# A change to a kernel

A Trainium2 kernel in raw Bass. Each change is traced through the code before it is run; then its result is given, and at the end why.

## The inputs

The reference program's inputs, by name, type and shape:

~~~text
x: float32 [128, 32, 512]
cond_128: float32 [128, 128]
L0_cond_W0: float32 [128, 128]
L0_cond_b0: float32 [128]
L0_cond_W1: float32 [128, 128]
L0_cond_b1: float32 [128]
L0_cond_W2: float32 [128, 8]
L0_cond_b2: float32 [8]
L0_cond_weight: float32 [8, 32, 32, 1]
L0_cond_bias_k: float32 [8, 32]
L0_ffn_W_base: float32 [512, 512]
L0_ffn_b_base: float32 [512]
L0_ffn_A_w: float32 [16, 512]
L0_ffn_B_w: float32 [512, 16]
L0_ffn_router_w: float32 [8, 512]
L0_ffn_cores: float32 [8, 16, 16]
~~~

## The kernel

This version passes the check below. Parts that the changes do not touch are left out, as marked.

~~~python
from contextlib import ExitStack
import concourse.bass as bass
from concourse import mybir
F32 = mybir.dt.float32
F32R = mybir.dt.float32r
ALU = mybir.AluOpType
ACT = mybir.ActivationFunctionType
AX_X = mybir.AxisListType.X
P = 128
WARM = {"start": 8, "condT": 2, "h1": 3, "h2": 1}
def adaln_ffn(nc, x, cond, W0, b0, W1, b1, W2, b2, weight, bias_k, W_base, b_base, A_w, B_w,
              router_w, cores, out):
    BATCH, CH, D = x.shape
    KC = W2.shape[1]
    O = W_base.shape[0]
    E, R, _ = cores.shape
    SPT = P // CH
    TILES = BATCH * CH // P
    PAIRS = TILES // 2
    LAST = TILES - 1
    DC = D // P
    OH = O // 2
    OB = O // P
    SM = R + E
    COLS = (OH + SM, OH)
    SCALING = 2.0
    KO = KC * CH
    KCH = KO // P
    SK = SPT * KC
    assert E * R == P and O == DC * P and D % P == 0 and KO % P == 0 and TILES % 8 == 0 and BATCH == P
    assert DC == SPT and CH == 32
    HIGH, MIDDLE, LOW, BIAS = 0, 32, 64, 96
    NBIAS = 5
    XBUFS = 8
    OBUFS = 8
    RBUFS = 8
    TBUFS = 4
    UBUFS = 6
    ABUFS = 4
    EARLY = 2
    LOW_DVE = 3
    S0 = 4
    LATE = TILES - 2
# ... lines 44 to 46 left out
    with ExitStack() as ctx:
        def sb(name, shape, dt=F32):
            return ctx.enter_context(nc.sbuf_tensor(name, shape, dt))
        def ps(name, shape):
            return ctx.enter_context(nc.psum_tensor(name, shape, F32))
        def sem(name):
            return ctx.enter_context(nc.semaphore(name))
        ident = sb("ident", [P, P])
        one = sb("one", [P, 1])
        gelu_one = sb("gelu_one", [P, 1])
        exp_one = sb("exp_one", [P, 1])
        ones_row = sb("ones_row", [1, P])
        cond_sb = sb("cond_sb", [P, P])
        condT = sb("condT", [P, P])
        W0_sb = sb("W0_sb", [P, P])
        W1_sb = sb("W1_sb", [P, P])
        W2_sb = sb("W2_sb", [P, KC])
        b0_col = sb("b0_col", [P, 1])
        b1_col = sb("b1_col", [P, 1])
        b2_row = sb("b2_row", [1, KC])
        h1T = sb("h1T", [P, P])
        h2T = sb("h2T", [P, P])
        cnmax = sb("cnmax", [P, 1])
# ... lines 70 to 80 left out
        attm = sb("attm", [SK, TILES])
        kwn = sb("kwn", [P, KCH, CH])
        kw4 = sb("kw4", [P, KCH, SPT, CH])
        kwrep = sb("kwrep", [P, KC, CH])
        kbrep = sb("kbrep", [SK, CH])
        kbblk = sb("kbblk", [SK, SPT, CH])
# ... lines 87 to 91 left out
        aggb_col = sb("aggb_col", [P, TILES])
# ... lines 93 to 97 left out
        cores_sb = sb("cores_sb", [P, R])
        WT_h = sb("WT_h", [P, DC, 2, COLS[0]], F32R)
        WT_l = sb("WT_l", [P, DC, 2, COLS[0]], F32R)
        wsum_s = sb("wsum_s", [P, SM])
# ... lines 102 to 104 left out
        wsum_a = sb("wsum_a", [SM, 1])
# ... lines 106 to 124 left out
        zT_l = sb("zT_l", [P, 2 * P], F32R)
        tail_s = sb("tail_s", [P, 2, 2, P], F32R)
        out_sb = sb("out_sb", [P, OBUFS, O])
        banks = ps("banks", [P, 7, 512])
        pz = ps("pz", [P, 512])
        R1, U0 = 4, 5
        xT_bank = (U0 + 1, 1)
        def xT_ps_of(t):
            return banks[:, xT_bank[t]].rearrange("p (c n) -> p c n", c=DC)
        w_banks = [banks[:, c] for c in range(OB)]
        arT = banks[:, R1, 0:DC * SM]
        kwrep_ps = banks[:, R1, 0:KO]
        attcol_ps = banks[:, R1, 0:TILES * KC]
        bwT = banks[0:2 * R, 3]
        wsumT = banks[0:OB, 2, 0:P]
        attm_ps = pz[0:SK, 0:TILES]
        aggb_col_ps = pz[:, P:P + TILES]
        aggb_row_ps = pz[0:TILES, 2 * P:3 * P]
        wsum_bc = pz[:, 3 * P:3 * P + SM]
        zT_ps_t = pz[:, 0:2 * P]
        mT_ps_t = pz[0:BIAS, 2 * P:4 * P]
        def u_no(t, h):
            if t >= LATE:
                return 2 * LATE + 1 + (t - LATE) + 2 * h
            return 2 * t + h + 1
        def u_bank(t, h):
            if t == 1:
                return h
            if t >= LATE:
                return U0 + (t - LATE + h) % 2
            return U0 + h
        def r1_bank(t):
            return {27: U0, 29: U0 + 1, 31: U0}.get(t, R1)
        halves = ((26, 0), (27, 0), (26, 1), (27, 1), (28, 1), (28, 0), (29, 0), (29, 1), (30, 0), (31, 0))
        HALVED = halves[0][0]
        def half_no(t, h):
            return halves.index((t, h)) + 1
        def u_ps_of(t, h):
            return banks[:, u_bank(t, h), 0:COLS[h]]
        ld_cond, ld_w0, ld_w1, ld_w2 = sem("ld_cond"), sem("ld_w0"), sem("ld_w1"), sem("ld_w2")
        ld_b0, ld_b1, ld_b2, ld_kw, ld_kb = sem("ld_b0"), sem("ld_b1"), sem("ld_b2"), sem("ld_kw"), sem("ld_kb")
        ld_ar, ld_bw, ld_bb = sem("ld_ar"), sem("ld_bw"), sem("ld_bb")
        ld_wb = [sem(f"ld_wb{c}") for c in range(OB)]
        ld_cores = sem("ld_cores")
        ld_x = [sem(f"ld_x{j}") for j in range(XBUFS)]
        ld_r = [sem(f"ld_r{j}") for j in range(RBUFS // 2)]
        stored = [sem(f"stored{j}") for j in range(OBUFS)]
        rows_back, tail_rows = sem("rows_back"), sem("tail_rows")
        one_set, ones_set, zeros_set, w0_h_ok = sem("one_set"), sem("ones_set"), sem("zeros_set"), sem("w0_h_ok")
        masks_ok, sel4_ok, sel_ok, kw4_ok = sem("masks_ok"), sem("sel4_ok"), sem("sel_ok"), sem("kw4_ok")
        kwrep_ps_ok, kwrep_ok, kbblk_ok = sem("kwrep_ps_ok"), sem("kwrep_ok"), sem("kbblk_ok")
        ident_ok, tail_s_set = sem("ident_ok"), sem("tail_s_set")
        condT_ps, condT_ok = sem("condT_ps"), sem("condT_ok")
        h1_ps, h1_ok, h2_ps, h2_ok = sem("h1_ps"), sem("h1_ok"), sem("h2_ps"), sem("h2_ok")
        clog_ps, cnmax_ok, cexp_ok = sem("clog_ps"), sem("cnmax_ok"), sem("cexp_ok")
        crinv_ok, att_t_ok, att_s_ok = sem("crinv_ok"), sem("att_t_ok"), sem("att_s_ok")
        attcol_ps_ok, attcol_ok, attm_ps_ok, attm_ok = (
            sem("attcol_ps_ok"), sem("attcol_ok"), sem("attm_ps_ok"), sem("attm_ok"))
        term_ok, half_ok, quarter_ok, mixed_ok = sem("term_ok"), sem("half_ok"), sem("quarter_ok"), sem("mixed_ok")
        ablk_ok, ah_ok, al_ok = sem("ablk_ok"), sem("ah_ok"), sem("al_ok")
        aggb_ps, aggb_hl_ok, aggb_col_ok = sem("aggb_ps"), sem("aggb_hl_ok"), sem("aggb_col_ok")
        arT_ps, arT_h_ok, arT_l_ok = sem("arT_ps"), sem("arT_h_ok"), sem("arT_l_ok")
        wT_ps, wT_h_ok, wT_l_ok = sem("wT_ps"), sem("wT_h_ok"), sem("wT_l_ok")
        wsum_d_ok, wsum_act_ok, wsum_a_ok, wsum_bc_ps, wsum_ps = (
            sem("wsum_d_ok"), sem("wsum_act_ok"), sem("wsum_a_ok"), sem("wsum_bc_ps"), sem("wsum_ps"))
        wsum_h_ok, wsum_l_ok, wsum_s_ok, sbias_ok, sbias_p_ok = (
            sem("wsum_h_ok"), sem("wsum_l_ok"), sem("wsum_s_ok"), sem("sbias_ok"), sem("sbias_p_ok"))
        bb_h_ok, bb_l_ok = sem("bb_h_ok"), sem("bb_l_ok")
        bwT_ps, bwT_h_ok, bwT_l_ok = sem("bwT_ps"), sem("bwT_h_ok"), sem("bwT_l_ok")
        core_h_ok, core_l_ok = sem("core_h_ok"), sem("core_l_ok")
        xT_ps, xT_ok, xT_h_ok, xT_ld_ok, xT_lp_ok = (
            sem("xT_ps"), sem("xT_ok"), sem("xT_h_ok"), sem("xT_ld_ok"), sem("xT_lp_ok"))
# ... lines 197 to 204 left out
        def wait_past(eng, semaphore, n):
            if n > 0:
                eng.wait_ge(semaphore, n)
        def wait_low_x(eng, t):
            if t < LOW_DVE:
                eng.wait_ge(xT_ld_ok, t + 2)
            else:
                eng.wait_ge(xT_lp_ok, t - LOW_DVE + 1)
        @block.sync
        def _(sp):
            def load_wb(c):
                sp.dma_start(Wb_sb[:, c, :], W_base[c * P:(c + 1) * P, :]).then_inc(ld_wb[c], 16)
            def load_x(t):
                sp.dma_start(x_sb[:, t % XBUFS, :], x_t[t]).then_inc(ld_x[t % XBUFS], 16)
            def load_r(j):
                t, slot = 2 * j + EARLY, 2 * j % RBUFS * SPT
                wait_past(sp, xT_ok, 2 * j + 2 - RBUFS)
                for q in range(DC):
                    sp.dma_start(x_re[q * CH:(q + 1) * CH, slot:slot + 2 * SPT],
                                 x_q[q][:, t * SPT:(t + 2) * SPT]).then_inc(ld_r[j % (RBUFS // 2)], 16)
            sp.dma_start(cond_sb[:], cond).then_inc(ld_cond, 16)
            sp.dma_start(W0_sb[:], W0).then_inc(ld_w0, 16)
            sp.dma_start(W1_sb[:], W1).then_inc(ld_w1, 16)
            sp.dma_start(ar_sb[0:R, :], A_w).then_inc(ld_ar, 16)
            sp.dma_start(ar_sb[R:SM, :], router_w).then_inc(ld_ar, 16)
            load_wb(0)
            load_wb(1)
            load_x(0)
            load_wb(2)
            load_wb(3)
            load_x(1)
            for j in range(RBUFS // 2):
                load_r(j)
            sp.wait_ge(aggb_hl_ok, 2)
            for r, part in enumerate((0, 1, 0)):
                sp.dma_start(bias_rows[BIAS + r:BIAS + r + 1, :],
                             aggb_hl[:, part, :].bitcast(F32)).then_inc(rows_back, 16)
            sp.wait_ge(zeros_set, 1)
            sp.wait_ge(bb_l_ok, 1)
            sp.dma_start(tail_w[BIAS + 3:BIAS + NBIAS, :].bitcast(F32),
# ... lines 245 to 256 left out
            for t in range(TILES):
                if t < HALVED:
                    sp.wait_ge(final_ok, t + 1)
                elif t < LATE:
                    sp.wait_ge(final_half_ok, max(half_no(t, 0), half_no(t, 1)))
                else:
                    sp.wait_ge(final_half_ok, half_no(t, 0))
# ... lines 264 to 273 left out
            for j in range(OBUFS):
                sp.wait_ge(stored[j], 16 * (TILES // OBUFS + (1 if j == LAST % OBUFS else 0)))
        @block.gpsimd
        def _(pool):
            def low_x(t):
                pool.wait_ge(xT_h_ok, t + 1)
                pool.tensor_tensor(xT_l[:, t % TBUFS], xT[:, t % 2], xT_h[:, t % TBUFS].bitcast(F32),
                                   ALU.subtract).then_inc(xT_lp_ok, 1)
            def mixing_terms(p):
                flat = term[:].rearrange("p n k o -> p n (k o)")
# ... lines 284 to 296 left out
            def mixing_blocks(p):
                pool.wait_ge(mixed_ok, p + 1)
                wait_past(pool, al_ok, p)
                pool.tensor_tensor(ablk[:], term[:, :, 0:1, :].to_broadcast([P, 2, SPT, CH]),
                                   bmask[:].unsqueeze(1).unsqueeze(3).to_broadcast([P, 2, SPT, CH]),
                                   ALU.mult).then_inc(ablk_ok, 1)
            def mixing_matrices(p):
                mixing_terms(p)
                mixing_blocks(p)
            def low_matrices(p):
                pool.wait_ge(ah_ok, p + 1)
                pool.tensor_tensor(A_l[:, p % ABUFS].rearrange("p n t -> p (n t)"),
                                   ablk[:].rearrange("p n s o -> p (n s o)"),
                                   A_h[:, p % ABUFS].rearrange("p n t -> p (n t)").bitcast(F32),
                                   ALU.subtract).then_inc(al_ok, 1)
            def bias_rows_of(p):
                if p == 0:
                    pool.wait_ge(rows_back, 16 * 3)
                wait_past(pool, tail_ps, 2 * p - 2)
                pool.tensor_copy(tail_s[BIAS:BIAS + 3, p % 2].rearrange("p n t -> p (n t)"),
                                 bias_rows[BIAS:BIAS + 3, p * 2 * P:(p + 1) * 2 * P]).then_inc(brow_ok, 1)
            pool.memset(ident[:], 0.0).then_inc(ident_ok, 1)
            pool.wait_ge(ident_ok, 1)
            pool.affine_select(out=ident[:], in_=ident[:], compare_op=ALU.not_equal, fill=1.0, base=0,
                               pattern=[[-1, P]], channel_multiplier=1).then_inc(ident_ok, 1)
            pool.dma_start(kwn[:], weight.rearrange("(c k) o i one -> (k o) c (i one)", c=KCH)).then_inc(ld_kw, 16)
            pool.dma_start(kbrep[:], bias_k.unsqueeze(0).to_broadcast([SPT, KC, CH])).then_inc(ld_kb, 16)
            pool.dma_start(bb_row[:], b_base.unsqueeze(0)).then_inc(ld_bb, 16)
            pool.memset(core_h[:].bitcast(F32), 0.0)
            pool.memset(core_hl[:].bitcast(F32), 0.0)
            pool.memset(tail_w[:].bitcast(F32), 0.0).then_inc(zeros_set, 1)
            pool.wait_ge(zeros_set, 1)
            pool.memset(tail_s[BIAS:P].bitcast(F32), 1.0).then_inc(tail_s_set, 1)
            pool.wait_ge(tail_s_set, 1)
            pool.wait_ge(ld_kw, 16)
            pool.tensor_copy(kw4[:], kwn[:].unsqueeze(2).to_broadcast([P, KCH, SPT, CH])).then_inc(kw4_ok, 1)
            pool.wait_ge(kw4_ok, 1)
            pool.wait_ge(ld_kb, 16)
            pool.wait_ge(masks_ok, 3)
            pool.tensor_tensor(kbblk[:], kbrep[:].unsqueeze(1).to_broadcast([SK, SPT, CH]),
                               skmask[:].unsqueeze(2).to_broadcast([SK, SPT, CH]), ALU.mult).then_inc(kbblk_ok, 1)
            pool.wait_ge(kbblk_ok, 1)
            pool.wait_ge(ld_bb, 16)
            pool.tensor_copy(bb_hl[0:1, 0, :], bb_row[:]).then_inc(bb_h_ok, 1)
            pool.wait_ge(bb_h_ok, 1)
            pool.tensor_tensor(bb_hl[0:1, 1, :], bb_row[:], bb_hl[0:1, 0, :].bitcast(F32),
                               ALU.subtract).then_inc(bb_l_ok, 1)
            pool.wait_ge(bb_l_ok, 1)
            for n in range(2):
                pool.dma_start(Bw_sb[:, :, n, :], B_w.rearrange("(c p) r -> p c r", p=P)).then_inc(ld_bw, 16)
            pool.dma_start(cores_sb[:], cores.rearrange("e r q -> (e r) q")).then_inc(ld_cores, 16)
            pool.wait_ge(kwrep_ok, 1)
            pool.wait_ge(attcol_ok, 1)
            mixing_matrices(0)
            low_matrices(0)
            pool.wait_ge(al_ok, 1)
            mixing_terms(1)
            pool.wait_ge(mixed_ok, 2)
            low_x(3)
            pool.wait_ge(xT_lp_ok, 1)
            mixing_blocks(1)
            pool.wait_ge(ablk_ok, 2)
            low_x(4)
            pool.wait_ge(xT_lp_ok, 2)
            low_matrices(1)
            pool.wait_ge(al_ok, 2)
            low_x(5)
            pool.wait_ge(xT_lp_ok, 3)
            bias_rows_of(0)
            pool.wait_ge(brow_ok, 1)
            pool.wait_ge(wsum_s_ok, 1)
            pool.wait_ge(aggb_col_ok, 1)
            pool.tensor_tensor(sbias[:, S0:TILES], aggb_col[:, S0:TILES].unsqueeze(2).to_broadcast([P, TILES - S0, SM]),
                               wsum_s[:].unsqueeze(1).to_broadcast([P, TILES - S0, SM]), ALU.mult).then_inc(sbias_p_ok, 1)
            pool.wait_ge(sbias_p_ok, 1)
            for p in range(2, PAIRS):
                pool.wait_ge(brow_ok, p - 1)
                mixing_matrices(p)
                if p < PAIRS - 1:
                    pool.wait_ge(ablk_ok, p + 1)
                    low_x(2 * p + 2)
                    pool.wait_ge(xT_lp_ok, 2 * p)
                    low_matrices(p)
                    pool.wait_ge(al_ok, p + 1)
                    low_x(2 * p + 3)
                    pool.wait_ge(xT_lp_ok, 2 * p + 1)
                else:
                    low_matrices(p)
# ... lines 385 to 389 left out
        def _(pe):
            def product(t, h, c0=0, c1=DC):
                if c0 > 0:
                    pass
                elif t == 0:
                    pe.wait_ge(wT_l_ok, DC // 2 * (h + 1))
                    if h == 0:
                        pe.wait_ge(arT_l_ok, 1)
                elif t == 2:
                    pe.wait_ge(u_l_ok, u_no(0, h))
                elif t >= LATE:
                    if h == 0:
                        pe.wait_ge(u_l_ok, u_no(LATE - 1, t - LATE))
                    elif t == LATE:
                        pe.wait_ge(u_l_ok, u_no(LAST, 0))
                    else:
                        pe.wait_ge(final_half_ok, half_no(27, 1))
                elif t > 2:
                    pe.wait_ge(u_l_ok, u_no(t - 1, h))
                if c0 == 0 and h == 0 and t > 0:
                    wait_low_x(pe, t)
                for c in range(c0, c1):
                    if t == 0 and h == 0:
                        pe.wait_ge(xT_ld_ok, c // (DC // 2) + 1)
                    for n, (a, w) in enumerate(((xT_h, WT_h), (xT_h, WT_l), (xT_l, WT_h))):
                        last = pe.matmul(u_ps_of(t, h), a[:, t % TBUFS, c, :], w[:, c, h, 0:COLS[h]],
                                         start=(c == 0 and n == 0), stop=(c == DC - 1 and n == 2))
                if c1 == DC:
                    last.then_inc(u_ps, 1)
            def mix(t, h, bank):
                pe.wait_ge(u_l_ok, u_no(t, h))
                pe.wait_ge(al_ok, t // 2 + 1)
                a, n = t // 2 % ABUFS, t % 2
                for m, (left, right) in enumerate(((A_h, u_h), (A_h, u_l), (A_l, u_h))):
                    last = pe.matmul(banks[:, bank, 0:COLS[h]], left[:, a, n, :], right[:, t % UBUFS, h, 0:COLS[h]],
                                     start=(m == 0), stop=(m == 2))
                return last
            def mix_first(t):
                if t < 2:
                    pe.wait_ge(u_l_ok, u_no(1, t))
                elif t == 2:
                    pe.wait_ge(wsum_l_ok, 1)
                elif t == 3:
                    pe.wait_ge(bwT_l_ok, 1)
                if t >= LATE:
                    pe.wait_ge(final_half_ok, half_no(t - 4, 0))
                else:
                    wait_past(pe, final_ok, t - 3)
                mix(t, 0, t % 4).then_inc(mix_ps, 1)
# ... lines 439 to 454 left out
            def z_transposes(p):
                wait_past(pe, mT_l_ok, p)
                for n in range(2):
                    pe.wait_ge(z_ok, 2 * p + n + 1)
                    pe.transpose(zT_ps_t[:, n * P:(n + 1) * P], z[:, n].rearrange("p e r -> p (e r)"),
                                 ident[:]).then_inc(zT_ps, 1)
            def core_pair(p):
                if p == 0:
                    pe.wait_ge(core_l_ok, 1)
                pe.wait_ge(zT_l_ok, p + 1)
                pe.matmul(mT_ps_t, core_hl[:], zT_h[:], start=True, stop=False)
                pe.matmul(mT_ps_t, core_h[:], zT_l[:], start=False, stop=True).then_inc(mT_ps, 1)
            def tail(t):
                if t == 0:
                    pe.wait_ge(tail_rows, 64)
                    pe.wait_ge(bwT_l_ok, 1)
                pe.wait_ge(brow_ok, t // 2 + 1)
                pe.wait_ge(mT_l_ok, t // 2 + 1)
                for h, bank in enumerate((t % 4, r1_bank(t))):
                    last = pe.matmul(banks[:, bank, 0:OH], tail_s[:, t // 2 % 2, t % 2, :],
                                     tail_w[:, h * OH:(h + 1) * OH], start=False, stop=True, skip_group_check=True)
                    if t == LAST and h == 0:
                        last.then_inc(tail_ps, 1)
                last.then_inc(tail_ps, 1)
            def keep_busy(n):
                for _ in range(n):
                    pe.transpose(banks[:, U0, 0:P], ident[:], ident[:])
            def transposes_w(c):
                pe.wait_ge(ld_wb[c], 16)
                for k in range(DC):
                    last = pe.transpose(w_banks[c][:, k * P:(k + 1) * P],
                                        Wb_sb[:, c].rearrange("p (d k) -> p k d", k=DC)[:, k, :], ident[:])
                last.then_inc(wT_ps, 1)
            def transposes_x(t):
                pe.wait_ge(ld_x[t], 16)
                if t == 1:
                    pe.wait_ge(wT_l_ok, 2)
                for k in range(DC):
                    last = pe.transpose(xT_ps_of(t)[:, k, :], x_sb[:, t].rearrange("p (d k) -> p k d", k=DC)[:, k, :],
                                        ident[:])
                last.then_inc(xT_ps, 1)
            pe.wait_ge(ident_ok, 2)
            keep_busy(WARM["start"])
            pe.wait_ge(ld_cond, 16)
            pe.transpose(pz[:, 0:P], cond_sb[:], ident[:]).then_inc(condT_ps, 1)
            keep_busy(WARM["condT"])
            pe.wait_ge(ld_w0, 16)
            pe.wait_ge(condT_ok, 1)
            pe.matmul(pz[:, P:2 * P], W0_sb[:], condT[:], start=True, stop=True).then_inc(h1_ps, 1)
            keep_busy(WARM["h1"])
            pe.wait_ge(ld_w1, 16)
            pe.wait_ge(h1_ok, 1)
            pe.matmul(pz[:, 0:P], W1_sb[:], h1T[:], start=True, stop=True).then_inc(h2_ps, 1)
            keep_busy(WARM["h2"])
            transposes_w(0)
            transposes_w(1)
            pe.wait_ge(ld_w2, 16)
            pe.wait_ge(ld_b2, 16)
            pe.wait_ge(ones_set, 1)
            pe.wait_ge(h2_ok, 1)
            pe.matmul(pz[:, P:P + KC], h2T[:], W2_sb[:], start=True, stop=False)
            pe.matmul(pz[:, P:P + KC], ones_row[:], b2_row[:], start=False, stop=True).then_inc(clog_ps, 1)
            pe.wait_ge(ld_ar, 32)
            for k in range(DC):
                last = pe.transpose(arT[:, k * SM:(k + 1) * SM],
                                    ar_sb[:].rearrange("p (d k) -> p k d", k=DC)[:, k, :], ident[0:SM, 0:SM])
            last.then_inc(arT_ps, 1)
            transposes_x(0)
            pe.wait_ge(kw4_ok, 1)
            pe.wait_ge(arT_l_ok, 1)
            for c in range(KCH):
                last = pe.transpose(kwrep_ps[:, c * P:(c + 1) * P], kw4[:, c].rearrange("p s i -> p (s i)"), ident[:])
            last.then_inc(kwrep_ps_ok, 1)
            transposes_w(2)
            pe.wait_ge(cexp_ok, 1)
            pe.wait_ge(wsum_a_ok, 1)
            pe.matmul(wsum_bc, wsum_a[:].to_broadcast([SM, P]), ident[0:SM, 0:SM],
                      start=True, stop=True).then_inc(wsum_bc_ps, 1)
            product(0, 0)
            pe.wait_ge(sel_ok, 1)
            pe.wait_ge(kwrep_ok, 1)
            pe.wait_ge(att_t_ok, 1)
            pe.matmul(attcol_ps, sel[:].rearrange("p s i -> p (s i)"), att_t[:].rearrange("p t k -> p (t k)"),
                      start=True, stop=True).then_inc(attcol_ps_ok, 1)
            transposes_w(3)
            transposes_x(1)
            product(0, 1)
            pe.wait_ge(wsum_s_ok, 1)
            pe.wait_ge(att_s_ok, 1)
            pe.matmul(attm_ps, att_s[:].rearrange("p s k -> p (s k)"), tmask[:],
                      start=True, stop=True).then_inc(attm_ps_ok, 1)
            product(1, 0)
            pe.wait_ge(attm_ok, 1)
            pe.wait_ge(kbblk_ok, 1)
            pe.matmul(aggb_col_ps, kbblk[:].rearrange("p s o -> p (s o)"), attm[:], start=True, stop=True)
            pe.matmul(aggb_row_ps, attm[:], kbblk[:].rearrange("p s o -> p (s o)"),
                      start=True, stop=True).then_inc(aggb_ps, 1)
            product(1, 1)
            product(2, 0)
            mix_first(0)
            mix_first(1)
            product(2, 1)
            pe.wait_ge(ld_bw, 32)
            for c in range(OB):
                last = pe.transpose(bwT[:, c * P:(c + 1) * P],
                                    Bw_sb[:, c].rearrange("p n r -> p (n r)"), ident[:])
            last.then_inc(bwT_ps, 1)
            pe.wait_ge(wsum_d_ok, 1)
            pe.wait_ge(wsum_act_ok, 3)
            pe.transpose(wsumT, wsum_col[:], ident[:]).then_inc(wsum_ps, 1)
            product(3, 0)
            product(3, 1)
# ... lines 567 to 607 left out
        def _(act):
            def high_x(t):
                if t < EARLY:
                    act.wait_ge(xT_ps, t + 1)
                else:
                    act.wait_ge(xT_ok, t - EARLY + 1)
                if t >= TBUFS:
                    act.wait_ge(u_ps, u_no(t - TBUFS, 1))
                act.activation(xT_h[:, t % TBUFS], xT_ps_of(t) if t < EARLY else xT[:, t % 2],
                               ACT.Copy).then_inc(xT_h_ok, 1)
            def high_u(t, h):
                act.wait_ge(u_ps, u_no(t, h))
                wait_past(act, tail_ps, t - UBUFS + 1)
                act.activation(u_h[:, t % UBUFS, h, 0:COLS[h]], u_ps_of(t, h), ACT.Copy).then_inc(u_h_ok, 1)
            def high_matrices(p):
                act.wait_ge(ablk_ok, p + 1)
                wait_past(act, tail_ps, 2 * (p - ABUFS) + 2)
                act.activation(A_h[:, p % ABUFS].rearrange("p n t -> p (n t)"),
                               ablk[:].rearrange("p n s o -> p (n s o)"), ACT.Copy).then_inc(ah_ok, 1)
            def exps(t):
                p, n = t // 2, t % 2
                act.wait_ge(nmax_ok, p + 1)
                act.activation(eprob[:, n], small[:, n, R:SM], ACT.Exp, bias=nmax[:, n:n + 1],
                               accum_out=esum[:, n:n + 1]).then_inc(eprob_ok, 1)
            def high_zT(p):
                act.wait_ge(zT_ps, 2 * p + 2)
                act.activation(zT_h[:], zT_ps_t, ACT.Copy).then_inc(zT_h_ok, 1)
            def high_mT(p):
                act.wait_ge(mT_ps, p + 1)
                wait_past(act, tail_ps, 2 * p - 2)
                act.activation(tail_s[0:BIAS, p % 2].rearrange("p n t -> p (n t)"), mT_ps_t,
                               ACT.Copy).then_inc(mT_h_ok, 1)
            def high_w(c):
                act.wait_ge(wT_ps, c + 1)
                cols = slice(c % 2 * P, (c % 2 + 1) * P)
                act.activation(WT_h[:, :, c // 2, cols], w_banks[c].rearrange("p (k o) -> p k o", k=DC),
                               ACT.Copy).then_inc(wT_h_ok, 1)
            def sum_w(c):
                act.wait_ge(ld_wb[c], 16)
                act.activation(scrap[:, c % 2], Wb_sb[:, c, :], ACT.Copy,
                               accum_out=wsum_col[:, c:c + 1]).then_inc(wsum_act_ok, 1)
            def final_second(t):
                act.wait_ge(tail_ps, t + 2 if t == LAST else t + 1)
                act.wait_ge(stored[t % OBUFS], 16 * (t // OBUFS))
                act.activation(out_sb[:, t % OBUFS, OH:O], banks[:, r1_bank(t), 0:OH],
                               ACT.Copy).then_inc(final_act_ok, 1)
            act.dma_start(b0_col[:], b0.unsqueeze(1)).then_inc(ld_b0, 16)
            act.dma_start(b1_col[:], b1.unsqueeze(1)).then_inc(ld_b1, 16)
            act.dma_start(W2_sb[:], W2).then_inc(ld_w2, 16)
            act.dma_start(b2_row[:], b2.unsqueeze(0)).then_inc(ld_b2, 16)
            act.wait_ge(one_set, 1)
            act.activation(gelu_one[:], one[:], ACT.Gelu)
            act.wait_ge(ld_b0, 16)
            act.wait_ge(h1_ps, 1)
            act.activation(h1T[:], pz[:, P:2 * P], ACT.Gelu, bias=b0_col[:, 0:1]).then_inc(h1_ok, 1)
            act.wait_ge(ld_b1, 16)
            act.wait_ge(h2_ps, 1)
            act.activation(h2T[:], pz[:, 0:P], ACT.Gelu, bias=b1_col[:, 0:1]).then_inc(h2_ok, 1)
            act.activation(exp_one[:], one[:], ACT.Exp)
            high_w(1)
            act.wait_ge(arT_ps, 1)
            act.activation(WT_h[:, :, 0, OH:OH + SM], arT.rearrange("p (c s) -> p c s", c=DC),
                           ACT.Copy).then_inc(arT_h_ok, 1)
            act.wait_ge(cnmax_ok, 1)
            act.activation(cexp[:], pz[:, P:P + KC], ACT.Exp, bias=cnmax[:, 0:1],
                           accum_out=csum[:, 0:1]).then_inc(cexp_ok, 1)
            high_x(0)
            act.wait_ge(kwrep_ps_ok, 1)
            act.activation(kwrep[:].rearrange("p k o -> p (k o)"), kwrep_ps, ACT.Copy).then_inc(kwrep_ok, 1)
            high_w(2)
            sum_w(1)
            high_u(0, 0)
            act.wait_ge(attcol_ps_ok, 1)
            act.activation(attcol[:].rearrange("p t k -> p (t k)"), attcol_ps, ACT.Copy).then_inc(attcol_ok, 1)
            high_w(3)
            high_x(1)
            high_u(0, 1)
            act.wait_ge(attm_ps_ok, 1)
            act.activation(attm[:], attm_ps, ACT.Copy).then_inc(attm_ok, 1)
            sum_w(2)
            high_x(2)
            high_u(1, 0)
            high_matrices(0)
            sum_w(3)
            high_u(1, 1)
            high_x(3)
            high_u(2, 0)
            act.wait_ge(ld_cores, 16)
            act.wait_ge(zeros_set, 1)
            for core in (core_h, core_hl):
                act.activation(core[:].rearrange("p (n c) -> p n c", n=3)[:, :, 0:R],
                               cores_sb[:].unsqueeze(1).to_broadcast([P, 3, R]), ACT.Copy).then_inc(core_h_ok, 1)
            exps(0)
            exps(1)
# ... lines 702 to 708 left out
            act.wait_ge(wsum_ps, 1)
            act.activation(wsum_hl[:, 0, :], wsumT, ACT.Copy).then_inc(wsum_h_ok, 1)
            high_matrices(1)
            high_u(3, 1)
# ... lines 713 to 745 left out
        def _(dve):
            def low(out_, whole, high):
                return dve.tensor_tensor(out_, whole, high.bitcast(F32), ALU.subtract)
            def transpose_x(t):
                j, slot = (t - EARLY) // 2, (t - EARLY) % RBUFS * SPT
                dve.wait_ge(ld_r[j % (RBUFS // 2)], 16 * DC * (j // (RBUFS // 2) + 1))
                if t >= EARLY + 2:
                    dve.wait_ge(xT_h_ok, t - 1)
                    wait_low_x(dve, t - 2)
                dve.transpose(xT[:, t % 2].rearrange("p c (s i) -> p c s i", s=SPT),
                              x_re[:, slot:slot + SPT].rearrange("p s (d c) -> p c s d", c=DC)).then_inc(xT_ok, 1)
            def low_x(t):
                dve.wait_ge(xT_h_ok, t + 1)
                if t == 0:
                    for c in (0, DC // 2):
                        low(xT_l[:, t, c:c + DC // 2], xT_ps_of(t)[:, c:c + DC // 2],
                            xT_h[:, t, c:c + DC // 2]).then_inc(xT_ld_ok, 1)
                else:
                    low(xT_l[:, t], xT_ps_of(t) if t < EARLY else xT[:, t % 2], xT_h[:, t]).then_inc(xT_ld_ok, 1)
            def low_u(t, h):
                dve.wait_ge(u_h_ok, u_no(t, h))
                low(u_l[:, t % UBUFS, h, 0:COLS[h]], u_ps_of(t, h), u_h[:, t % UBUFS, h, 0:COLS[h]]).then_inc(u_l_ok, 1)
            def small_columns(p):
                wait_past(dve, z_ok, 2 * p)
                dve.wait_ge(mix_ps, 2 * p + 2)
                if p == 0:
                    dve.wait_ge(sbias_ok, 1)
                elif p == S0 // 2:
                    dve.wait_ge(sbias_p_ok, 1)
                b = 2 * p % 4
                dve.tensor_tensor(small[:], banks[:, b:b + 2, OH:OH + SM], sbias[:, 2 * p:2 * p + 2, :],
                                  ALU.add).then_inc(small_ok, 1)
                dve.wait_ge(small_ok, p + 1)
                dve.tensor_reduce(nmax[:], small[:, :, R:SM], AX_X, ALU.max, negate=True).then_inc(nmax_ok, 1)
            def routed(p):
                dve.wait_ge(eprob_ok, 2 * p + 2)
                dve.reciprocal(rinv[:], esum[:]).then_inc(rinv_ok, 1)
                wait_past(dve, zT_ps, 2 * p)
                dve.wait_ge(rinv_ok, p + 1)
                for n in range(2):
                    dve.scalar_tensor_tensor(out=z[:, n], in0=small[:, n, 0:R].unsqueeze(1).to_broadcast([P, E, R]),
                                             scalar=rinv[:, n:n + 1],
                                             in1=eprob[:, n].unsqueeze(2).to_broadcast([P, E, R]),
                                             op0=ALU.mult, op1=ALU.mult).then_inc(z_ok, 1)
            def low_zT(p):
                dve.wait_ge(zT_h_ok, p + 1)
                low(zT_l[:], zT_ps_t, zT_h[:]).then_inc(zT_l_ok, 1)
            def low_mT(p):
                dve.wait_ge(mT_h_ok, p + 1)
                rows = tail_s[MIDDLE:MIDDLE + R, p % 2].rearrange("p n t -> p (n t)")
                low(rows, mT_ps_t[MIDDLE:MIDDLE + R, :], rows).then_inc(mT_l_ok, 1)
            def final(t):
                dve.wait_ge(ld_x[t % XBUFS], 16 * (t // XBUFS + 1))
                wait_past(dve, stored[t % OBUFS], 16 * (t // OBUFS))
                dve.wait_ge(tail_ps, t + 1)
                dve.tensor_tensor(out_sb[:, t % OBUFS, :].rearrange("p (h o) -> p h o", h=2),
                                  banks[:, t % 4:r1_bank(t) + 1:r1_bank(t) - t % 4, 0:OH],
                                  x_sb[:, t % XBUFS, :].rearrange("p (h o) -> p h o", h=2),
                                  ALU.add).then_inc(final_ok, 1)
            def final_half(t, h):
                dve.wait_ge(ld_x[t % XBUFS], 16 * (t // XBUFS + 1))
                dve.wait_ge(stored[t % OBUFS], 16 * (t // OBUFS))
                dve.wait_ge(tail_ps, t + 1)
                cols = slice(h * OH, (h + 1) * OH)
                dve.tensor_tensor(out_sb[:, t % OBUFS, cols], banks[:, (t % 4, r1_bank(t))[h], 0:OH],
                                  x_sb[:, t % XBUFS, cols], ALU.add).then_inc(final_half_ok, 1)
            def low_w(c):
                if c == 0:
                    dve.wait_ge(w0_h_ok, 1)
                else:
                    dve.wait_ge(wT_h_ok, c)
                cols = slice(c % 2 * P, (c % 2 + 1) * P)
                low(WT_l[:, :, c // 2, cols], w_banks[c].rearrange("p (k o) -> p k o", k=DC),
                    WT_h[:, :, c // 2, cols]).then_inc(wT_l_ok, 1)
            def sum_w(c):
                dve.wait_ge(ld_wb[c], 16)
                dve.tensor_reduce(wsum_col[:, c:c + 1], Wb_sb[:, c, :], AX_X, ALU.add).then_inc(wsum_d_ok, 1)
            dve.memset(one[:], 1.0).then_inc(one_set, 1)
            dve.memset(ones_row[:], 1.0).then_inc(ones_set, 1)
            dve.wait_ge(ident_ok, 2)
            dve.tensor_reduce(sel4[:], ident[:].rearrange("p (t s) -> p s t", s=SPT), AX_X, ALU.add).then_inc(sel4_ok, 1)
            dve.tensor_reduce(tmask[:], ident[:].rearrange("p (t s) -> p t s", s=SPT), AX_X, ALU.add).then_inc(masks_ok, 1)
            dve.tensor_reduce(bmask[:], ident[:].rearrange("p (s o) -> p s o", s=SPT), AX_X, ALU.add).then_inc(masks_ok, 1)
            dve.tensor_reduce(skmask[:], ident[0:SK, 0:SK].rearrange("p (s k) -> p s k", s=SPT), AX_X,
                              ALU.add).then_inc(masks_ok, 1)
            dve.wait_ge(sel4_ok, 1)
            dve.tensor_copy(sel[:], sel4[:].unsqueeze(2).to_broadcast([P, SPT, CH])).then_inc(sel_ok, 1)
            dve.wait_ge(condT_ps, 1)
            dve.tensor_copy(condT[:], pz[:, 0:P]).then_inc(condT_ok, 1)
            dve.wait_ge(ld_ar, 32)
            dve.tensor_reduce(wsum_a[:], ar_sb[:], AX_X, ALU.add).then_inc(wsum_a_ok, 1)
            sum_w(0)
            dve.wait_ge(wT_ps, 1)
            dve.tensor_copy(WT_h[:, :, 0, 0:P], w_banks[0].rearrange("p (k o) -> p k o", k=DC)).then_inc(w0_h_ok, 1)
            low_w(0)
            dve.wait_ge(clog_ps, 1)
            dve.tensor_reduce(cnmax[:], pz[:, P:P + KC], AX_X, ALU.max, negate=True).then_inc(cnmax_ok, 1)
            low_w(1)
            dve.wait_ge(arT_h_ok, 1)
            low(WT_l[:, :, 0, OH:OH + SM], arT.rearrange("p (c s) -> p c s", c=DC),
                WT_h[:, :, 0, OH:OH + SM]).then_inc(arT_l_ok, 1)
            low_x(0)
            dve.wait_ge(cexp_ok, 1)
            dve.reciprocal(crinv[:], csum[:]).then_inc(crinv_ok, 1)
            dve.wait_ge(crinv_ok, 1)
            dve.wait_ge(masks_ok, 3)
            dve.scalar_tensor_tensor(out=att_t[:], in0=cexp[:].unsqueeze(1).to_broadcast([P, TILES, KC]),
                                     scalar=crinv[:, 0:1], in1=tmask[:].unsqueeze(2).to_broadcast([P, TILES, KC]),
                                     op0=ALU.mult, op1=ALU.mult).then_inc(att_t_ok, 1)
            low_w(2)
            dve.scalar_tensor_tensor(out=att_s[:], in0=cexp[:].unsqueeze(1).to_broadcast([P, SPT, KC]),
                                     scalar=crinv[:, 0:1], in1=sel4[:].unsqueeze(2).to_broadcast([P, SPT, KC]),
                                     op0=ALU.mult, op1=ALU.mult).then_inc(att_s_ok, 1)
            dve.wait_ge(wsum_bc_ps, 1)
            dve.tensor_copy(wsum_s[:], wsum_bc).then_inc(wsum_s_ok, 1)
            low_u(0, 0)
            low_w(3)
            low_x(1)
            transpose_x(2)
            low_u(0, 1)
            low_x(2)
            low_u(1, 0)
            transpose_x(3)
            dve.wait_ge(aggb_ps, 1)
            dve.tensor_copy(aggb_col[:], aggb_col_ps).then_inc(aggb_col_ok, 1)
            dve.wait_ge(wsum_s_ok, 1)
            dve.wait_ge(aggb_col_ok, 1)
            dve.tensor_tensor(sbias[:, 0:S0], aggb_col[:, 0:S0].unsqueeze(2).to_broadcast([P, S0, SM]),
                              wsum_s[:].unsqueeze(1).to_broadcast([P, S0, SM]), ALU.mult).then_inc(sbias_ok, 1)
            low_u(1, 1)
            dve.tensor_copy(aggb_hl[:, 0, :], aggb_row_ps).then_inc(aggb_hl_ok, 1)
            dve.wait_ge(aggb_hl_ok, 1)
            low(aggb_hl[:, 1, :], aggb_row_ps, aggb_hl[:, 0, :]).then_inc(aggb_hl_ok, 1)
            low_u(2, 0)
            small_columns(0)
            transpose_x(4)
            low_u(2, 1)
            routed(0)
            dve.wait_ge(bwT_h_ok, 2)
            dve.scalar_tensor_tensor(out=tail_w[LOW:LOW + R, :], in0=bwT[0:R], scalar=SCALING,
                                     in1=tail_w[HIGH:HIGH + R, :].bitcast(F32),
                                     op0=ALU.mult, op1=ALU.subtract).then_inc(bwT_l_ok, 1)
            dve.wait_ge(wsum_h_ok, 1)
            low(wsum_hl[:, 1, :], wsumT, wsum_hl[:, 0, :]).then_inc(wsum_l_ok, 1)
            low_u(3, 0)
            transpose_x(5)
            low_zT(0)
            low_u(3, 1)
            dve.wait_ge(core_h_ok, 2)
            low(core_hl[:, R:2 * R], cores_sb[:], core_h[:, 0:R]).then_inc(core_l_ok, 1)
            transpose_x(6)
            for p in range(2, PAIRS - 1):
# ... lines 898 to 933 left out
_INS = ['x', 'cond_128', 'L0_cond_W0', 'L0_cond_b0', 'L0_cond_W1', 'L0_cond_b1', 'L0_cond_W2', 'L0_cond_b2',
        'L0_cond_weight', 'L0_cond_bias_k', 'L0_ffn_W_base', 'L0_ffn_b_base', 'L0_ffn_A_w', 'L0_ffn_B_w',
        'L0_ffn_router_w', 'L0_ffn_cores']
def kernel(**inputs):
# ... lines 938 to 943 left out
    for name in _INS:
        a = _np.ascontiguousarray(inputs[name])
        arrays[f"in_{name}_dram"] = a
        args.append(nc.dram_tensor(f"in_{name}_dram", a.shape, _mybir.dt.from_np(a.dtype), kind="ExternalInput").ap())
    out = nc.dram_tensor("out_0_dram", inputs['x'].shape, _mybir.dt.float32, kind="ExternalOutput").ap()
# ... lines 949 to 952 left out
~~~

## The check

Each version is built for the chip and then run in the instruction-level simulator with its race detector on. The run must end, and the outputs must be finite and agree with the reference within bounds. A version can fail by a data race, a semaphore race, a deadlock, NaN or inf, wrong values, a read of memory that it has not written, or a refusal by the build. The simulator fills memory that was never written with NaN and refuses most reads of bytes that still belong to an earlier tile.

## Change 1, to the kernel above

~~~diff
--- before.py
+++ after.py
@@ -7,7 +7,7 @@
 ACT = mybir.ActivationFunctionType
 AX_X = mybir.AxisListType.X
 P = 128
-WARM = {"start": 8, "condT": 2, "h1": 3, "h2": 1}
+WARM = {"start": 8, "condT": 2, "h1": 3}
 def adaln_ffn(nc, x, cond, W0, b0, W1, b1, W2, b2, weight, bias_k, W_base, b_base, A_w, B_w,
               router_w, cores, out):
     BATCH, CH, D = x.shape
@@ -128,10 +128,10 @@
         banks = ps("banks", [P, 7, 512])
         pz = ps("pz", [P, 512])
         R1, U0 = 4, 5
-        xT_bank = (U0 + 1, 1)
+        xT_bank = (U0 + 1, 3)
         def xT_ps_of(t):
             return banks[:, xT_bank[t]].rearrange("p (c n) -> p c n", c=DC)
-        w_banks = [banks[:, c] for c in range(OB)]
+        w_banks = [banks[:, b] for b in (0, 1, 2, 1)]
         arT = banks[:, R1, 0:DC * SM]
         kwrep_ps = banks[:, R1, 0:KO]
         attcol_ps = banks[:, R1, 0:TILES * KC]
@@ -144,6 +144,8 @@
         zT_ps_t = pz[:, 0:2 * P]
         mT_ps_t = pz[0:BIAS, 2 * P:4 * P]
         def u_no(t, h):
+            if t < 2:
+                return 1 + t + 2 * h
             if t >= LATE:
                 return 2 * LATE + 1 + (t - LATE) + 2 * h
             return 2 * t + h + 1
@@ -170,7 +172,7 @@
         ld_r = [sem(f"ld_r{j}") for j in range(RBUFS // 2)]
         stored = [sem(f"stored{j}") for j in range(OBUFS)]
         rows_back, tail_rows = sem("rows_back"), sem("tail_rows")
-        one_set, ones_set, zeros_set, w0_h_ok = sem("one_set"), sem("ones_set"), sem("zeros_set"), sem("w0_h_ok")
+        one_set, ones_set, zeros_set = sem("one_set"), sem("ones_set"), sem("zeros_set")
         masks_ok, sel4_ok, sel_ok, kw4_ok = sem("masks_ok"), sem("sel4_ok"), sem("sel_ok"), sem("kw4_ok")
         kwrep_ps_ok, kwrep_ok, kbblk_ok = sem("kwrep_ps_ok"), sem("kwrep_ok"), sem("kbblk_ok")
         ident_ok, tail_s_set = sem("ident_ok"), sem("tail_s_set")
@@ -182,7 +184,8 @@
             sem("attcol_ps_ok"), sem("attcol_ok"), sem("attm_ps_ok"), sem("attm_ok"))
         term_ok, half_ok, quarter_ok, mixed_ok = sem("term_ok"), sem("half_ok"), sem("quarter_ok"), sem("mixed_ok")
         ablk_ok, ah_ok, al_ok = sem("ablk_ok"), sem("ah_ok"), sem("al_ok")
-        aggb_ps, aggb_hl_ok, aggb_col_ok = sem("aggb_ps"), sem("aggb_hl_ok"), sem("aggb_col_ok")
+        aggb_ps, aggb_row_ps_ok, aggb_hl_ok, aggb_col_ok = (
+            sem("aggb_ps"), sem("aggb_row_ps_ok"), sem("aggb_hl_ok"), sem("aggb_col_ok"))
         arT_ps, arT_h_ok, arT_l_ok = sem("arT_ps"), sem("arT_h_ok"), sem("arT_l_ok")
         wT_ps, wT_h_ok, wT_l_ok = sem("wT_ps"), sem("wT_h_ok"), sem("wT_l_ok")
         wsum_d_ok, wsum_act_ok, wsum_a_ok, wsum_bc_ps, wsum_ps = (
@@ -230,9 +233,9 @@
             load_wb(0)
             load_wb(1)
             load_x(0)
+            load_x(1)
             load_wb(2)
             load_wb(3)
-            load_x(1)
             for j in range(RBUFS // 2):
                 load_r(j)
             sp.wait_ge(aggb_hl_ok, 2)
@@ -342,9 +345,9 @@
             pool.tensor_tensor(bb_hl[0:1, 1, :], bb_row[:], bb_hl[0:1, 0, :].bitcast(F32),
                                ALU.subtract).then_inc(bb_l_ok, 1)
             pool.wait_ge(bb_l_ok, 1)
+            pool.dma_start(cores_sb[:], cores.rearrange("e r q -> (e r) q")).then_inc(ld_cores, 16)
             for n in range(2):
                 pool.dma_start(Bw_sb[:, :, n, :], B_w.rearrange("(c p) r -> p c r", p=P)).then_inc(ld_bw, 16)
-            pool.dma_start(cores_sb[:], cores.rearrange("e r q -> (e r) q")).then_inc(ld_cores, 16)
             pool.wait_ge(kwrep_ok, 1)
             pool.wait_ge(attcol_ok, 1)
             mixing_matrices(0)
@@ -360,8 +363,6 @@
             pool.wait_ge(xT_lp_ok, 2)
             low_matrices(1)
             pool.wait_ge(al_ok, 2)
-            low_x(5)
-            pool.wait_ge(xT_lp_ok, 3)
             bias_rows_of(0)
             pool.wait_ge(brow_ok, 1)
             pool.wait_ge(wsum_s_ok, 1)
@@ -369,6 +370,8 @@
             pool.tensor_tensor(sbias[:, S0:TILES], aggb_col[:, S0:TILES].unsqueeze(2).to_broadcast([P, TILES - S0, SM]),
                                wsum_s[:].unsqueeze(1).to_broadcast([P, TILES - S0, SM]), ALU.mult).then_inc(sbias_p_ok, 1)
             pool.wait_ge(sbias_p_ok, 1)
+            low_x(5)
+            pool.wait_ge(xT_lp_ok, 3)
             for p in range(2, PAIRS):
                 pool.wait_ge(brow_ok, p - 1)
                 mixing_matrices(p)
@@ -487,8 +490,6 @@
                 last.then_inc(wT_ps, 1)
             def transposes_x(t):
                 pe.wait_ge(ld_x[t], 16)
-                if t == 1:
-                    pe.wait_ge(wT_l_ok, 2)
                 for k in range(DC):
                     last = pe.transpose(xT_ps_of(t)[:, k, :], x_sb[:, t].rearrange("p (d k) -> p k d", k=DC)[:, k, :],
                                         ident[:])
@@ -505,51 +506,50 @@
             pe.wait_ge(ld_w1, 16)
             pe.wait_ge(h1_ok, 1)
             pe.matmul(pz[:, 0:P], W1_sb[:], h1T[:], start=True, stop=True).then_inc(h2_ps, 1)
-            keep_busy(WARM["h2"])
-            transposes_w(0)
-            transposes_w(1)
-            pe.wait_ge(ld_w2, 16)
-            pe.wait_ge(ld_b2, 16)
-            pe.wait_ge(ones_set, 1)
-            pe.wait_ge(h2_ok, 1)
-            pe.matmul(pz[:, P:P + KC], h2T[:], W2_sb[:], start=True, stop=False)
-            pe.matmul(pz[:, P:P + KC], ones_row[:], b2_row[:], start=False, stop=True).then_inc(clog_ps, 1)
             pe.wait_ge(ld_ar, 32)
             for k in range(DC):
                 last = pe.transpose(arT[:, k * SM:(k + 1) * SM],
                                     ar_sb[:].rearrange("p (d k) -> p k d", k=DC)[:, k, :], ident[0:SM, 0:SM])
             last.then_inc(arT_ps, 1)
+            transposes_w(0)
+            transposes_w(1)
             transposes_x(0)
+            pe.wait_ge(ld_w2, 16)
+            pe.wait_ge(ld_b2, 16)
+            pe.wait_ge(ones_set, 1)
+            pe.wait_ge(h2_ok, 1)
+            pe.wait_ge(wsum_a_ok, 1)
+            pe.matmul(pz[:, P:P + KC], h2T[:], W2_sb[:], start=True, stop=False)
+            pe.matmul(pz[:, P:P + KC], ones_row[:], b2_row[:], start=False, stop=True)
+            pe.matmul(wsum_bc, wsum_a[:].to_broadcast([SM, P]), ident[0:SM, 0:SM],
+                      start=True, stop=True).then_inc(clog_ps, 1)
             pe.wait_ge(kw4_ok, 1)
             pe.wait_ge(arT_l_ok, 1)
             for c in range(KCH):
                 last = pe.transpose(kwrep_ps[:, c * P:(c + 1) * P], kw4[:, c].rearrange("p s i -> p (s i)"), ident[:])
             last.then_inc(kwrep_ps_ok, 1)
+            transposes_x(1)
+            product(0, 0)
             transposes_w(2)
-            pe.wait_ge(cexp_ok, 1)
-            pe.wait_ge(wsum_a_ok, 1)
-            pe.matmul(wsum_bc, wsum_a[:].to_broadcast([SM, P]), ident[0:SM, 0:SM],
-                      start=True, stop=True).then_inc(wsum_bc_ps, 1)
-            product(0, 0)
             pe.wait_ge(sel_ok, 1)
             pe.wait_ge(kwrep_ok, 1)
             pe.wait_ge(att_t_ok, 1)
             pe.matmul(attcol_ps, sel[:].rearrange("p s i -> p (s i)"), att_t[:].rearrange("p t k -> p (t k)"),
                       start=True, stop=True).then_inc(attcol_ps_ok, 1)
             transposes_w(3)
-            transposes_x(1)
-            product(0, 1)
+            product(1, 0)
             pe.wait_ge(wsum_s_ok, 1)
             pe.wait_ge(att_s_ok, 1)
             pe.matmul(attm_ps, att_s[:].rearrange("p s k -> p (s k)"), tmask[:],
                       start=True, stop=True).then_inc(attm_ps_ok, 1)
-            product(1, 0)
+            product(0, 1)
             pe.wait_ge(attm_ok, 1)
             pe.wait_ge(kbblk_ok, 1)
-            pe.matmul(aggb_col_ps, kbblk[:].rearrange("p s o -> p (s o)"), attm[:], start=True, stop=True)
-            pe.matmul(aggb_row_ps, attm[:], kbblk[:].rearrange("p s o -> p (s o)"),
+            pe.matmul(aggb_col_ps, kbblk[:].rearrange("p s o -> p (s o)"), attm[:],
                       start=True, stop=True).then_inc(aggb_ps, 1)
             product(1, 1)
+            pe.wait_ge(aggb_col_ok, 1)
+            pe.transpose(aggb_row_ps, aggb_col[:], ident[:]).then_inc(aggb_row_ps_ok, 1)
             product(2, 0)
             mix_first(0)
             mix_first(1)
@@ -663,34 +663,33 @@
             act.wait_ge(ld_b1, 16)
             act.wait_ge(h2_ps, 1)
             act.activation(h2T[:], pz[:, 0:P], ACT.Gelu, bias=b1_col[:, 0:1]).then_inc(h2_ok, 1)
-            act.activation(exp_one[:], one[:], ACT.Exp)
-            high_w(1)
             act.wait_ge(arT_ps, 1)
             act.activation(WT_h[:, :, 0, OH:OH + SM], arT.rearrange("p (c s) -> p c s", c=DC),
                            ACT.Copy).then_inc(arT_h_ok, 1)
+            high_w(0)
+            high_w(1)
+            high_x(0)
+            act.activation(exp_one[:], one[:], ACT.Exp)
             act.wait_ge(cnmax_ok, 1)
             act.activation(cexp[:], pz[:, P:P + KC], ACT.Exp, bias=cnmax[:, 0:1],
                            accum_out=csum[:, 0:1]).then_inc(cexp_ok, 1)
-            high_x(0)
-            act.wait_ge(kwrep_ps_ok, 1)
-            act.activation(kwrep[:].rearrange("p k o -> p (k o)"), kwrep_ps, ACT.Copy).then_inc(kwrep_ok, 1)
+            high_x(1)
+            high_u(0, 0)
             high_w(2)
-            sum_w(1)
-            high_u(0, 0)
             act.wait_ge(attcol_ps_ok, 1)
             act.activation(attcol[:].rearrange("p t k -> p (t k)"), attcol_ps, ACT.Copy).then_inc(attcol_ok, 1)
             high_w(3)
-            high_x(1)
-            high_u(0, 1)
+            sum_w(1)
+            high_u(1, 0)
             act.wait_ge(attm_ps_ok, 1)
             act.activation(attm[:], attm_ps, ACT.Copy).then_inc(attm_ok, 1)
+            high_x(2)
+            high_u(0, 1)
+            high_matrices(0)
             sum_w(2)
-            high_x(2)
-            high_u(1, 0)
-            high_matrices(0)
-            sum_w(3)
             high_u(1, 1)
             high_x(3)
+            sum_w(3)
             high_u(2, 0)
             act.wait_ge(ld_cores, 16)
             act.wait_ge(zeros_set, 1)
@@ -810,10 +809,7 @@
                 dve.tensor_tensor(out_sb[:, t % OBUFS, cols], banks[:, (t % 4, r1_bank(t))[h], 0:OH],
                                   x_sb[:, t % XBUFS, cols], ALU.add).then_inc(final_half_ok, 1)
             def low_w(c):
-                if c == 0:
-                    dve.wait_ge(w0_h_ok, 1)
-                else:
-                    dve.wait_ge(wT_h_ok, c)
+                dve.wait_ge(wT_h_ok, c + 1)
                 cols = slice(c % 2 * P, (c % 2 + 1) * P)
                 low(WT_l[:, :, c // 2, cols], w_banks[c].rearrange("p (k o) -> p k o", k=DC),
                     WT_h[:, :, c // 2, cols]).then_inc(wT_l_ok, 1)
@@ -835,16 +831,16 @@
             dve.wait_ge(ld_ar, 32)
             dve.tensor_reduce(wsum_a[:], ar_sb[:], AX_X, ALU.add).then_inc(wsum_a_ok, 1)
             sum_w(0)
-            dve.wait_ge(wT_ps, 1)
-            dve.tensor_copy(WT_h[:, :, 0, 0:P], w_banks[0].rearrange("p (k o) -> p k o", k=DC)).then_inc(w0_h_ok, 1)
-            low_w(0)
-            dve.wait_ge(clog_ps, 1)
-            dve.tensor_reduce(cnmax[:], pz[:, P:P + KC], AX_X, ALU.max, negate=True).then_inc(cnmax_ok, 1)
-            low_w(1)
             dve.wait_ge(arT_h_ok, 1)
             low(WT_l[:, :, 0, OH:OH + SM], arT.rearrange("p (c s) -> p c s", c=DC),
                 WT_h[:, :, 0, OH:OH + SM]).then_inc(arT_l_ok, 1)
+            low_w(0)
+            low_w(1)
             low_x(0)
+            dve.wait_ge(clog_ps, 1)
+            dve.tensor_reduce(cnmax[:], pz[:, P:P + KC], AX_X, ALU.max, negate=True).then_inc(cnmax_ok, 1)
+            dve.wait_ge(kwrep_ps_ok, 1)
+            dve.tensor_copy(kwrep[:].rearrange("p k o -> p (k o)"), kwrep_ps).then_inc(kwrep_ok, 1)
             dve.wait_ge(cexp_ok, 1)
             dve.reciprocal(crinv[:], csum[:]).then_inc(crinv_ok, 1)
             dve.wait_ge(crinv_ok, 1)
@@ -852,27 +848,27 @@
             dve.scalar_tensor_tensor(out=att_t[:], in0=cexp[:].unsqueeze(1).to_broadcast([P, TILES, KC]),
                                      scalar=crinv[:, 0:1], in1=tmask[:].unsqueeze(2).to_broadcast([P, TILES, KC]),
                                      op0=ALU.mult, op1=ALU.mult).then_inc(att_t_ok, 1)
-            low_w(2)
+            dve.tensor_copy(wsum_s[:], wsum_bc).then_inc(wsum_s_ok, 1)
+            low_x(1)
             dve.scalar_tensor_tensor(out=att_s[:], in0=cexp[:].unsqueeze(1).to_broadcast([P, SPT, KC]),
                                      scalar=crinv[:, 0:1], in1=sel4[:].unsqueeze(2).to_broadcast([P, SPT, KC]),
                                      op0=ALU.mult, op1=ALU.mult).then_inc(att_s_ok, 1)
-            dve.wait_ge(wsum_bc_ps, 1)
-            dve.tensor_copy(wsum_s[:], wsum_bc).then_inc(wsum_s_ok, 1)
             low_u(0, 0)
+            low_w(2)
             low_w(3)
-            low_x(1)
             transpose_x(2)
+            low_u(1, 0)
+            low_x(2)
             low_u(0, 1)
-            low_x(2)
-            low_u(1, 0)
-            transpose_x(3)
             dve.wait_ge(aggb_ps, 1)
             dve.tensor_copy(aggb_col[:], aggb_col_ps).then_inc(aggb_col_ok, 1)
+            transpose_x(3)
             dve.wait_ge(wsum_s_ok, 1)
             dve.wait_ge(aggb_col_ok, 1)
             dve.tensor_tensor(sbias[:, 0:S0], aggb_col[:, 0:S0].unsqueeze(2).to_broadcast([P, S0, SM]),
                               wsum_s[:].unsqueeze(1).to_broadcast([P, S0, SM]), ALU.mult).then_inc(sbias_ok, 1)
             low_u(1, 1)
+            dve.wait_ge(aggb_row_ps_ok, 1)
             dve.tensor_copy(aggb_hl[:, 0, :], aggb_row_ps).then_inc(aggb_hl_ok, 1)
             dve.wait_ge(aggb_hl_ok, 1)
             low(aggb_hl[:, 1, :], aggb_row_ps, aggb_hl[:, 0, :]).then_inc(aggb_hl_ok, 1)
@@ -881,13 +877,13 @@
             transpose_x(4)
             low_u(2, 1)
             routed(0)
+            low_u(3, 0)
             dve.wait_ge(bwT_h_ok, 2)
             dve.scalar_tensor_tensor(out=tail_w[LOW:LOW + R, :], in0=bwT[0:R], scalar=SCALING,
                                      in1=tail_w[HIGH:HIGH + R, :].bitcast(F32),
                                      op0=ALU.mult, op1=ALU.subtract).then_inc(bwT_l_ok, 1)
             dve.wait_ge(wsum_h_ok, 1)
             low(wsum_hl[:, 1, :], wsumT, wsum_hl[:, 0, :]).then_inc(wsum_l_ok, 1)
-            low_u(3, 0)
             transpose_x(5)
             low_zT(0)
             low_u(3, 1)
~~~

### Trace

1. Hunks in order.
 - `WARM` loses "h2". `xT_bank` becomes (6, 3). `w_banks` becomes banks 0, 1, 2, 1. `u_no` for t<2 becomes `1 + t + 2 * h`.
 - `w0_h_ok` is removed; `aggb_row_ps_ok` is added.
 - SP loads x tile 1 before W blocks 2 and 3. Pool loads cores before `Bw_sb` and runs `low_x(5)` after `sbias`.
 - `transposes_x(1)` loses its `wT_l_ok` wait.
 - PE: `arT` moves first, `wsum_bc` joins the `clog` step, the order becomes product(0,0), (1,0), (0,1), (1,1), and `aggb_row_ps` becomes a transpose of `aggb_col`.
 - ACT is reordered, gains `high_w(0)` and loses the `kwrep` copy.
 - DVE is reordered, gains the `kwrep` copy, loses the W0 copy, and moves `low_u(3, 0)` up.

2. Do the counters still match? `u_no` gives (0,0)=1, (1,0)=2, (0,1)=3, (1,1)=4, then (2,0)=5. PE products run in that order, ACT runs high_u (0,0), (1,0), (0,1), (1,1), (2,0), and DVE low_u has the same order. So `u_ps`, `u_h_ok` and `u_l_ok` name the right halves. `high_x(4)` waits `u_no(0,1)`=3 and `high_x(5)` waits 4. PE matmuls complete in order by the Trainium skill's page on TensorE, so the slots of tiles 0 and 1 are free.

3. `wT_h_ok`: ACT now runs high_w 0, 1, 2, 3, and `low_w(c)` waits c+1. `xT_ld_ok`: low_x(0) adds 2, low_x(1) gives 3, low_x(2) gives 4; `wait_low_x` waits t+2. Counts agree.

4. Bank 1 now serves W1, W3, u(1,1) and mix 1. Can `transposes_w(3)` overwrite W1 too early? It follows `product(0, 0)`, which waits `wT_l_ok` 2; low_w(1) itself waited for high_w(1). Closed. `product(1, 1)` then overwrites W3 after `product(0, 1)` waited `wT_l_ok` 4. `mix_first(1)` waits `u_no(1, 1)`=4. Closed.

5. Bank 0: W0, then u(1,0), then mix 0. `product(1, 0)` has no bank wait of its own, but `wT_l_ok` 2 was met in product(0,0), after both reads of W0. `mix_first(0)` waits `u_no(1, 0)`=2, after low_u(1,0).

6. Bank 3: the lost wait in `transposes_x(1)` guarded a W bank. Nothing printed writes bank 3 before it. high_x(1) and low_x(1) are ordered by `xT_h_ok` 2. `bwT` writes there after product(1,0) waited `xT_ld_ok` 3. Bank 2: `wsumT` comes after product(0,1) waited for low_w(3), hence low_w(2).

7. Banks 5 and 6: u(0,0) in 5 follows PE's own keep_busy writes. u(0,1) in 6 follows both reads of xT 0, since product(0,0) waited `xT_ld_ok` 2. Products (2,0) and (2,1) wait `u_l_ok` 1 and 3, which are low_u(0,0) and low_u(0,1).

8. Bank 4: `arT` is read by ACT, then by DVE after `arT_h_ok`; kwrep transposes wait `arT_l_ok`. DVE reads `kwrep_ps` after `kwrep_ps_ok`, and PE waits `kwrep_ok` before `attcol_ps`. No two engines meet there in the printed lines. The entry of mix_second is partly left out.

9. `pz` is one bank, and the Trainium skill's PSUM page makes even two concurrent readers collide. Does joining `wsum_bc` to `clog` cause that? PE writes both groups, then increments `clog_ps` on the last. DVE reads cnmax; ACT's cexp waits `cnmax_ok`; DVE waits `cexp_ok` before reading `wsum_bc`. The reads are serial. The clog group is finished before wsum_bc's start clears bits. The dropped `cexp_ok` wait on PE is replaced by issuing wsum_bc before any read is released.

10. Next `pz` writes: attm waits `wsum_s_ok` and `att_s_ok`, which follow cexp. aggb_col waits `attm_ok`. The new transpose waits `aggb_col_ok`, so DVE's read is over. DVE reads the row part after `aggb_row_ps_ok`. A later z transpose waits `z_ok`, which DVE posts after both row reads on its FIFO queue.

11. Is the transpose legal and right? `aggb_col` is [128, 32] fp32, the output is 32 partitions by 128, the identity is 128 by 128. All 128 rows and 32 columns of `aggb_col` are written by the DVE copy. Its value is (kbblk.T attm).T = attm.T kbblk, the old product.

12. Can the new order cycle? PE to clog needs `h2_ok` and `wsum_a_ok`; DVE posts the latter before any wait on arT. DVE's arT_l, low_w(0), low_w(1) and low_x(0) need ACT's copies, which need only the PE transposes issued before clog. cexp then follows cnmax. PE's kwrep transposes need `kw4_ok`, free of these. DVE's kwrep copy precedes its `cexp_ok` wait, and cexp does not need it.

13. Further: PE waits `att_t_ok`; DVE gives it before low_x(1). ACT's high_x(1) needs transposes_x(1), which is issued before product(0,0). ACT's high_w(3) needs transposes_w(3), after attcol. DVE's low_w(3) then lets product(0,1) go. ACT's attm needs only high_u(1,0) before it. ACT's high_x(2) needs transpose_x(2), whose inputs are loads.

14. PE's new wait on `aggb_col_ok`: DVE reaches it after low_u(1,0), low_x(2), low_u(0,1), needing u(0,1) from product(0,1), already issued. PE's product(1,1) needs nothing more. ACT's high_matrices(0) needs pool's ablk, whose waits `kwrep_ok` and `attcol_ok` are met. high_x(3) needs transpose_x(3), which follows aggb_col only. `wsum_act_ok` 3 follows that. The chain ends.

15. `low_u(3, 0)` now precedes bwT_l and wsum_l. product(3,0) needs `u_l_ok` 5 and `xT_lp_ok` 1, neither behind those two. The ACT high_u(3,0) must sit in the left-out lines before `wsum_ps`; an unseen wait there cannot be judged. Pool's `low_x(5)` after sbias: `rows_back` and the sbias inputs do not depend on it, and its count stays 3.

16. Read before write: cexp, csum, kwrep and WT_h all have their producer and wait above. `w0_h_ok` and WARM["h2"] have no printed user left. Both DVE reads after DVE writes in the moved lines keep `crinv_ok`, `aggb_col_ok` and `aggb_hl_ok`. ACT's sum_w(1) and sum_w(3) share one scrap slot; high_x(3) between them waits `xT_ok` 2, which DVE posts after low_u(1,0) waited for high_u(1,0), issued after sum_w(1).

17. Weighed together, no printed line shows a fault. The riskiest new access is W3 and then u(1,1) in the reused bank 1, closed by `wT_l_ok` 2 in product(0,0) and 4 in product(0,1). The forecast is a pass, with the residue in the left-out lines.

Verdict before the run: it passes the check (chance of passing: 87 in 100).

### Result

The version passed the check. It also gave the right result on a Trainium2 chip.

## Why change 1 passed

A near version failed with a data race:

~~~text
PsumBankConflict: PSUM bank conflict (core 0): Activation READ(pz) and the earlier DVE READ(pz) both use PSUM bank 7, partitions 0-31, and nothing orders them: the earlier instruction is DVE instruction #17 and engine Activation is only synchronized with DVE instructions through #16.
Prior Instruction I-2800 : DVE TensorCopy out=[dt.float32@wsum_s_set:[[24, 128], [1, 24]]] in=[dt.float32@pz_set+384:[[512, 128], [1, 24]]]  update:S[wsum_s_ok]++1
[cut]
~~~

From that version to this one:

~~~diff
--- before.py
+++ after.py
@@ -840,5 +840,4 @@
             dve.wait_ge(clog_ps, 1)
             dve.tensor_reduce(cnmax[:], pz[:, P:P + KC], AX_X, ALU.max, negate=True).then_inc(cnmax_ok, 1)
-            dve.tensor_copy(wsum_s[:], wsum_bc).then_inc(wsum_s_ok, 1)
             dve.wait_ge(kwrep_ps_ok, 1)
             dve.tensor_copy(kwrep[:].rearrange("p k o -> p (k o)"), kwrep_ps).then_inc(kwrep_ok, 1)
@@ -850,4 +849,5 @@
                                      scalar=crinv[:, 0:1], in1=tmask[:].unsqueeze(2).to_broadcast([P, TILES, KC]),
                                      op0=ALU.mult, op1=ALU.mult).then_inc(att_t_ok, 1)
+            dve.tensor_copy(wsum_s[:], wsum_bc).then_inc(wsum_s_ok, 1)
             low_x(1)
             dve.scalar_tensor_tensor(out=att_s[:], in0=cexp[:].unsqueeze(1).to_broadcast([P, SPT, KC]),
~~~

The place where the near version failed is `pz`, a single PSUM bank. The change puts `wsum_bc` in the same PE step as the `clog` product, though as an accumulation group of its own, so one `clog_ps` releases both results. ACT's `cexp` read and DVE's `wsum_s` copy then use that bank at different columns.

`act.wait_ge(cnmax_ok, 1)` puts `cexp` after DVE's `cnmax` read. `dve.wait_ge(cexp_ok, 1)`, which precedes the `wsum_s` copy on DVE's queue, puts that copy after `cexp`. All three reads are serial.

The near version issued the copy right after the `cnmax` reduce, ahead of the `cexp_ok` wait. Its message names that copy as DVE instruction #17 and says Activation is synchronized with DVE only through #16. Counted in the printed DVE queue, the `cnmax` reduce is #16, so this is the wait on `cnmax_ok`. The printed part does not name the Activation read, but `cexp` is the read of `pz` that follows that wait, and the next one, `attm`, is ordered behind `wsum_s_ok` through PE.

The deciding rule comes from the message and the Trainium skill's PSUM page: two engines must not use one bank and quadrant at once, even as two readers at different columns. In the kernel before the change, PE waited `cexp_ok` before writing `wsum_bc`, and DVE waited `wsum_bc_ps`. The near version on a chip: not run.

The trace in hindsight. Step 9 decided it: "DVE waits `cexp_ok` before reading `wsum_bc`". That is the order the near version lacks.

Step 13 is false in "ACT's attm needs only high_u(1,0) before it": `attm` also has its own `attm_ps_ok` wait, and `high_w(3)` and `sum_w(1)` stand ahead on the queue. No cycle follows. Step 16 miscounts in "Both DVE reads": it names three semaphores, `crinv_ok`, `aggb_col_ok` and `aggb_hl_ok`, and all three waits are kept. Step 8 is false in "partly left out": no line of mix_second is printed.

Steps 8, 14 and 15 rested partly on left-out lines: the entry of mix_second, the rest of mixing_terms, and the place of `high_u(3, 0)`. The simulator pass settles those doubts for the checker, and the chip gave the right result.

To carry over. When results of two products in one PSUM bank and quadrant are released by one semaphore to two engines, check that every pair of reads across the engines is ordered by a wait, even where the columns differ.
